# A change to a kernel

A Trainium2 kernel in raw Bass. Each change is traced through the code before it is run; then its result is given, and at the end why.

## The inputs

From the reference program:

~~~python
kernel_name = 'mk_gnn_ffn_d1_gnn_r8_9da367'
~~~

The reference program's inputs, by name, type and shape:

~~~text
x: float32 [6250, 256]
src: int32 [106250]
dst: int32 [106250]
L0_gnn_W1: float32 [256, 256]
L0_gnn_al1: float32 [4, 64]
L0_gnn_ar1: float32 [4, 64]
L0_gnn_b1: float32 [256]
L0_gnn_W2: float32 [256, 256]
L0_gnn_al2: float32 [4, 64]
L0_gnn_ar2: float32 [4, 64]
L0_gnn_b2: float32 [256]
L0_ffn_W_gat: float32 [256, 16]
L0_ffn_att_src: float32 [4, 4]
L0_ffn_att_dst: float32 [4, 4]
L0_ffn_b_gat: float32 [16]
L0_ffn_ln_gamma: float32 [16]
L0_ffn_ln_beta: float32 [16]
L0_ffn_W1: float32 [4, 256, 512]
L0_ffn_b1: float32 [4, 512]
L0_ffn_W2: float32 [4, 512, 256]
L0_ffn_b2: float32 [4, 256]
L0_ffn_edge_index: int32 [2, 131072]
~~~

## The kernel

This version passes the check below. Parts that the changes do not touch are left out, as marked.

~~~python
import concourse.bass as bass
from concourse import mybir
from contextlib import ExitStack
FP = mybir.dt.float32
BF = mybir.dt.bfloat16
I32 = mybir.dt.int32
U32 = mybir.dt.uint32
ALU = mybir.AluOpType
ACT = mybir.ActivationFunctionType
X = mybir.AxisListType.X
P = 128
NODES = 6250
TILES = 50
# ... lines 14 to 16 left out
HEADS = 4
# ... lines 18 to 25 left out
ROUNDS = 4
STEPS = 4
# ... lines 28 to 39 left out
RANK_TILES = 8
# ... lines 41 to 47 left out
def width(d):
    return HEADS * (d + 1)
class Line:
    def __init__(self, eng, sem, spare):
        self.eng, self.sem, self.spare, self.at, self.k, self.per = eng, sem, spare, 0, None, 0
    def put(self, ins):
        ins.then_inc(self.sem, 1)
        self.at += 1
        return self.at
    def need(self, mark):
        self.eng.wait_ge(self.sem, mark if self.k is None else self.k * self.per + mark)
    def __call__(self, ins):
        self.need(self.put(ins))
    def hold(self, ins):
        self(ins)
        self.eng.sem_inc(self.spare, 1)
    def enter(self, k, per):
        assert self.k is None
        self.k, self.per, self.base = k, per, self.at
# ... lines 67 to 69 left out
        self.at = self.base + self.per * trips if trips is not None else None
    def settle(self):
        self.need(self.at)
def build(nc, t, out):
    ctx = ExitStack()
    with ctx:
# ... lines 76 to 80 left out
        def S(name):
            if name not in sems:
                sems[name] = ctx.enter_context(nc.semaphore(name))
            return sems[name]
# ... lines 85 to 91 left out
        phase_of = {"gnn1": 0, "gnn2": 1, "ffn": 2}
        def bodies(eng, L):
            most = MAX_STEPS // STEPS - 1
            g = layers[L]["g"]
            n = eng.value_load(counts[g][0:1, 0:1], min_val=least_bodies[g], max_val=most)
            if L == "gnn1":
                return 0, n
            if L == "gnn2":
                return n, n
            return eng.value_load(counts["gnn"][0:1, 0:1], min_val=least_bodies["gnn"], max_val=most) * 2, n
# ... lines 102 to 120 left out
        def hold(eng, sem, value):
            eng.wait_ge(sem, value)
            eng.sem_inc(S("spare"), 1)
# ... lines 124 to 128 left out
        table = {"gnn1": dram("table1", [SLOTS + 1, width(64) + 4]),
                 "gnn2": dram("table2", [SLOTS + 1 + P, width(64) + 4]),
                 "ffn": dram("table3", [SLOTS + 1, width(4) + 4])}
# ... lines 132 to 134 left out
        big1 = sb("big1", [P, (TILES + 1) * width(64)])
# ... lines 136 to 149 left out
        before = sb("before", [P, P])
        ident = sb("ident", [P, P])
        upto = sb("upto", [P, P])
        zero_b = sb("zero_b", [P, P], BF)
# ... lines 154 to 168 left out
        sums_f = sb("sums_f", [P, (TILES + 1) * width(4)])
        gates = sb("gates", [P, TILES * EXPERTS])
        ring_all = sb("ring", [P, STEPS * ROUNDS * (width(64) + 4)])
        ring_cols = ROUNDS * (width(64) + 4)
        dummy_row = ring_all[0:1, 14 * DIM:14 * DIM + width(64) + 4]
        dummy_row_f = ring_all[0:1, 15 * DIM + 64:15 * DIM + 64 + width(4) + 4]
        ring = [ring_all[:, s * ring_cols:(s + 1) * ring_cols].rearrange("p (r w) -> p r w", r=ROUNDS) for s in range(STEPS)]
        TURN = 5
        hist_steps = [b * STEPS + s for b in range(TURN) for s in range(STEPS) if s or b == TURN - 1]
        HIST_TURNS = GROUPS["ffn"] // len(hist_steps)
        HIST_BODIES = HIST_TURNS * TURN
        assert HIST_TURNS * len(hist_steps) == GROUPS["ffn"] and len(hist_steps) % 2 == 0
        ORDER_BODIES = -(-(TILES // PLACE_TILES + 1) // STEPS)
        SORT_EARLY = 10
        SORT_BODIES = -(-(17 * 18 // 2 + 1) // (STEPS - 1)) - SORT_EARLY
# ... lines 184 to 189 stand in the diff
        zbuf = sb("zbuf", [P, ROUNDS, HEADS])
        tmax = sb("tmax", [P, HEADS])
        idx = [sb(f"idx{h}", [P, 2 * ROUNDS], I32) for h in range(2)]
        tid = [sb(f"tid{h}", [1, 8], I32) for h in range(2)]
        place = [sb(f"place{h}", [1, 8], I32) for h in range(2)]
# ... lines 195 to 199 left out
        row = [sb(f"row{i}", [P, width(64) + 4]) for i in range(2)]
        row_f = [sb(f"row_f{i}", [P, width(4) + 4]) for i in range(2)]
# ... lines 202 to 210 left out
        at = [0]
# ... lines 212 to 227 left out
        at[0] = junk_at
# ... lines 229 to 232 left out
        at[0] = junk_at
# ... lines 234 to 239 left out
        at[0] = junk_at
# ... lines 241 to 247 left out
        at[0] = max(ends + [at[0]])
# ... lines 249 to 256 left out
        at[0] = off_at
# ... lines 258 to 312 left out
        bank = [ctx.enter_context(nc.psum_tensor(f"bank{b}", [P, 512], FP)) for b in range(8)]
# ... lines 314 to 330 left out
        def _(sp):
            cst = S("constants_loaded")
            def constants_in():
# ... lines 334 to 339 left out
                with nc.allow_non_contiguous_dma(reason="16 columns per row, 16 KB in all"):
                    sp.dma_start(wgat[:, :, 0:16], t["L0_ffn_W_gat"].rearrange("(k p) n -> p k n", p=P)).then_inc(cst, 16)
                sp.dma_start(b2rows[:, :, :], t["L0_ffn_b2"].rearrange("(o e) n -> o e n", o=1)).then_inc(cst, 16)
                with nc.allow_non_contiguous_dma(reason="a bias column per hidden chunk, 8 KB in all"):
# ... lines 344 to 361 left out
            def steps_out(g):
                sp.wait_ge(S("list_counts_ready"), list_base(g, "counts_ready") + 1)
                windows = sp.value_load(counts[g][0:1, 2:3], min_val=1, max_val=MAX_STEPS // WINDOW)
                view = step_dram[g].rearrange("(w c p v) -> w p c v", c=4, p=P, v=4)
                with nc.allow_non_contiguous_dma(reason="16 bytes per step"):
                    with sp.Fori(0, windows) as k:
                        hold(sp, S(g + "_window"), k * 2 + 2)
                        sp.dma_start(view[bass.ds(k, 1), :, :, :].rearrange("w p c v -> (w p) c v"), step_out).then_inc(S(g + "_steps_out"), 16)
                        hold(sp, S(g + "_steps_out"), k * 16 + 16)
                        sp.sem_inc(S(g + "_step_out_free"), 1)
            def slots_out(g):
# ... lines 373 to 376 left out
                extras = sp.value_load(counts[g][0:1, 1:2], min_val=1, max_val=MOST_EXTRA)
                view = slot_dram[g].rearrange("(u p c) -> u p c", p=P, c=WIDE)
                with sp.Fori(0, extras) as k:
                    hold(sp, S(g + "_extra"), k * 2 + 2)
                    sp.dma_start(view[bass.ds(k + TILES, 1), :, :].rearrange("u p c -> (u p) c"), extra_rows).then_inc(S(g + "_extra_out"), 16)
# ... lines 382 to 384 left out
            def walk(L):
                c = layers[L]
                g = c["g"]
                at_four = slot_dram[g].rearrange("(n r) -> n r", r=ROUNDS)
                places = bass.AP(at_four.tensor, 0, [[ROUNDS, (UNITS - 1) * P * WIDE // ROUNDS + WIDE // ROUNDS], [WIDE, P], [1, ROUNDS]])
# ... lines 390 to 392 left out
                def load_sources(h):
                    for q in range(2):
                        v = sp.value_load(place[h][0:1, 4 * q + 1:4 * q + 2], min_val=0, max_val=DUMMY_UNIT * P * WIDE // ROUNDS + WIDE // ROUNDS - 1)
                        sp.dma_start(idx[h][:, q * ROUNDS:(q + 1) * ROUNDS], places[bass.ds(v, 1), :, :].rearrange("s p r -> (s p) r")).then_inc(S(f"walk_idx_in{h}"), 16)
                def load_tiles(h, s):
                    sp.dma_start(tid[h][:, :], pairs[s, :]).then_inc(S(f"walk_tid_in{h}"), 16)
                def due_tile(k):
                    hold(sp, S("walk_tid_in0"), (done + k) * 16 + 16 * (phase_of[L] + 1))
                    return sp.value_load(tid[0][0:1, 2:3], min_val=0, max_val=TILES)
                def load_x(k, q):
                    hold(sp, S("slot_x_used"), k + 1)
                    sp.dma_start(slot_x_got, x_ranked.rearrange("(n p) w -> n p w", p=P)[bass.ds(q, 1), :, :].rearrange("n p w -> (n p) w")).then_inc(S("slot_x_in"), 16)
                if L == "gnn2":
                    sp.wait_ge(S("gnn1_walked"), 1)
                done, n = bodies(sp, L)
# ... lines 408 to 410 left out
                for h in range(2):
                    hold(sp, S(f"walk_place_in{h}"), done * 16 + 16 * (2 * phase_of[L] + 1))
                    load_sources(h)
                    load_place(h, slice(2 + h, 3 + h))
                def load_outputs(j, q, kept):
# ... lines 416 to 418 left out
                    for h in range(2):
                        tile = slice(q, q + 1) if isinstance(q, int) else bass.ds(q, 1)
                        sp.dma_start(y_back[h], y_dram[tile, :, 2 * h * DIM:(2 * h + 2) * DIM].rearrange("t p n -> (t p) n")).then_inc(S("y_in"), 16)
                def body(k, kept=None):
                    for h in range(2):
                        for s in (2 * h, 2 * h + 1):
                            hold(sp, S(f"walk_rows_in{s}"), (done + k) * (16 * ROUNDS) + 16 * ROUNDS)
                        hold(sp, S(f"walk_place_in{h}"), (done + k) * 16 + 16 * (2 * phase_of[L] + 2))
                        load_sources(h)
                        load_place(h, bass.ds(2 * k + (4 + h), 1))
                        if L == "gnn2" and h == 0:
# ... lines 430 to 436 stand in the diff
                if L == "ffn":
                    load_outputs(0, TILES, 16)
                    with sp.Fori(0, TILES) as k:
                        body(k, k * 16 + 16)
                    with sp.Fori(0, n - TILES) as k:
                        body(k + TILES, 16 * TILES + 16)
# ... lines 443 to 446 left out
                if L == "gnn2":
                    load_x(n, due_tile(n))
                for h in range(2):
                    hold(sp, S(f"walk_idx_in{h}"), (done + n) * 32 + 32 * (phase_of[L] + 1))
                    hold(sp, S(f"walk_tid_in{h}"), (done + n) * 16 + 16 * (phase_of[L] + 1))
                    hold(sp, S(f"walk_place_in{h}"), (done + n) * 16 + 16 * (2 * phase_of[L] + 2))
# ... lines 453 to 467 left out
            walk("gnn1")
            walk("gnn2")
# ... lines 470 to 480 left out
        def _(pool):
# ... lines 482 to 487 left out
            line(pool.memset(big1[:, :], 0.0))
# ... lines 489 to 491 left out
            pool.dma_start(table["gnn2"][DUMMY:DUMMY + 1, 0:132], dummy_row[:, 0:132]).then_inc(tile_sem("out", 0), 16)
            pool.dma_start(table["gnn2"][DUMMY:DUMMY + 1, 132:264], dummy_row[:, 132:264]).then_inc(S("slot_out"), 16)
            pool.dma_start(table["ffn"][DUMMY:DUMMY + 1, :], dummy_row_f[:, :]).then_inc(tile_sem("out", 1), 16)
            def gather(tile, tab, index, sem):
                pool.indirect_dma_start(tile, None, tab, bass.IndirectOffsetOnAxis(ap=index.bitcast(U32), axis=0)).then_inc(sem, 16)
            def scatter(tab, index, tile, sem, bound=None):
                kw = {} if bound is None else dict(bounds_check=bound, oob_is_err=False)
                pool.indirect_dma_start(tab, bass.IndirectOffsetOnAxis(ap=index.bitcast(U32), axis=0), tile, None, **kw).then_inc(sem, 16)
# ... lines 500 to 514 left out
            def sources(g):
# ... lines 516 to 521 left out
                extras = pool.value_load(counts[g][0:1, 1:2], min_val=1, max_val=MOST_EXTRA)
# ... lines 523 to 525 left out
            def walk(L):
                c = layers[L]
                g = c["g"]
                done, n = bodies(pool, L)
                def gathers(k, written=None):
                    for s in range(STEPS):
                        if s == 1 and written is not None:
                            slot_write(done + written + 2 if L == "gnn2" else written + 1)
                        if s % 2 == 0:
                            hold(pool, S(f"walk_idx_in{s // 2}"), (done + k) * 32 + 32 * (phase_of[L] + 1))
                        hold(pool, S(f"walk_rows_free{s}"), done + k + (phase_of[L] + 1))
                        for r in range(ROUNDS):
                            gather(c["ring"][s][:, r, :], table[L], idx[s // 2][:, (s % 2) * ROUNDS + r:(s % 2) * ROUNDS + r + 1],
                                   S(f"walk_rows_in{s}"))
                def slot_write(k):
# ... lines 541 to 545 left out
                    scatter(table["gnn2"], gi[0][:, :], row[0][:, :], S("slot_out")) if L == "gnn1" else scatter(x2_dram, gi[0][:, :], row[0][:, 0:DIM], S("slot_out"))
# ... lines 547 to 552 left out
                if L == "ffn":
                    slot_write(pool.value_load(counts["ffn"][0:1, 3:4], min_val=1, max_val=MAX_STEPS // STEPS - 1))
# ... lines 555 to 557 left out
                else:
                    if L == "gnn1":
                        slot_write(pool.value_load(counts["gnn"][0:1, 3:4], min_val=1, max_val=MAX_STEPS // STEPS - 1))
# ... lines 561 to 563 left out
                    else:
                        for j in range(3):
                            slot_write(done + n + j)
                        hold(pool, S("slot_out"), (done + n) * 16 + 48)
            def tiles_loop(name, source, target, tiles_out, bound=None, ahead=2):
# ... lines 569 to 574 left out
                def write(k):
                    for i in range(2):
                        hold(pool, tile_sem("index", i), tile_base(name, "index") + (k + 1))
                        hold(pool, tile_sem("out_ready", i), tile_base(name, "out_ready") + (k + 1))
                        scatter(target, gi[i][:, :], tiles_out[i] if isinstance(tiles_out[i], bass.AP) else tiles_out[i][:, :],
# ... lines 580 to 602 left out
            walk("gnn1")
            walk("gnn2")
            sources("ffn")
            tiles_loop("projf", x2_dram[0:SLOTS, :], table["ffn"], row_f)
            walk("ffn")
        @block.scalar
        def _(act):
# ... lines 610 to 622 stand in the diff
                    act.wait_ge(tile_sem("var", i), tile_base(name, "var") + (k + 1))
                    act.activation(rstd[i][:, 0:1], mv[i][:, 1:2], ACT.Sqrt, bias=eps_col[:, :]).then_inc(tile_sem("std", i), 1)
            def copies(name, k):
                for i in range(2):
                    hold(act, tile_sem("T", i), tile_base(name, "T") + (k + 1))
                    act.activation(xnT[i][:, :, :], bank[i][:, 0:DIM].rearrange("p (k n) -> p k n", k=2), ACT.Copy).then_inc(tile_sem("T_copied", i), 1)
                    if name == "projf":
                        act.activation(big2[:, bass.ds(k * 512 + i * DIM, DIM)], bank[i][:, 0:DIM], ACT.Copy).then_inc(S("expert_in_kept"), 1)
# ... lines 631 to 640 left out
            def copies1(k):
                for i in range(2):
                    hold(act, tile_sem("T", i), k + 1)
                    act.activation(xnT[i][:, :, :], bank[i][:, 0:DIM].rearrange("p (k n) -> p k n", k=2), ACT.Copy).then_inc(tile_sem("T_copied", i), 1)
                for i in range(2):
                    hold(act, tile_sem("feat", i), k + 1)
                    hold(act, S(f"rows1_out{i}"), k * 16 + 16)
                    w = width(64)
                    act.activation(row[i][:, 0:w].rearrange("p (h d) -> p h d", h=HEADS)[:, :, 0:64], bank[2 + i][:, 0:DIM].rearrange("p (h d) -> p h d", h=HEADS), ACT.Copy)
                    act.activation(row[i][:, w:w + 4], bank[2 + i][:, DIM:DIM + 4], ACT.Copy)
                    act.activation(packed[:, bass.ds(2 * k + i, 1), 4:8].bitcast(FP), bank[2 + i][:, DIM + 4:DIM + 8].unsqueeze(1), ACT.Copy).then_inc(S(f"rows1_read{i}"), 1)
                    hold(act, S(f"rows1_read{i}"), k + 2)
                    act.dma_start(table["gnn1"][0:SLOTS, :].rearrange("(n p) w -> n p w", p=P)[bass.ds(2 * k + i, 1), :, :].rearrange("n p w -> (n p) w"), row[i][:, :]).then_inc(S(f"rows1_out{i}"), 16)
            act.wait_ge(S("consts"), 1)
            act.dma_start(table["gnn1"][DUMMY:DUMMY + 1, :], dummy_row[:, :]).then_inc(S("rows1_out0"), 16)
# ... lines 656 to 672 left out
            def slot_exps(k):
                hold(act, S("slot_neg"), k + 1)
                act.activation(slot_neg, slot_neg, ACT.Exp).then_inc(S("slot_exp"), 1)
            def slot_turns(k):
                hold(act, S("slot_turned"), k + 1)
                act.activation(slot_xT, turned_ps.rearrange("p (k n) -> p k n", k=2), ACT.Copy).then_inc(S("slot_turned_in"), 1)
            def slot_rows(k):
                hold(act, S("slot_next"), k + 1)
                hold(act, S("slot_out"), k * 16 + 16)
                w = width(64)
                act.activation(row[0][:, 0:w].rearrange("p (h d) -> p h d", h=HEADS)[:, :, 0:64], next_ps[:, 0:DIM].rearrange("p (h d) -> p h d", h=HEADS), ACT.Copy)
                act.activation(row[0][:, w:w + 4], next_ps[:, DIM:DIM + 4], ACT.Copy)
                act.activation(slot_er, next_ps[:, DIM + 4:DIM + 8], ACT.Copy).then_inc(S("slot_row"), 1)
            act.sem_inc(S("slot_row"), 1)
# ... lines 687 to 697 stand in the diff
            slot_rows(n)
            walk("gnn2")
            projection("projf", roots)
            done, n = bodies(act, "ffn")
            act.sem_inc(S("gelued"), EXPERTS)
            act.sem_inc(S("y_kept"), EXPERTS)
# ... lines 704 to 710 left out
            def keep(k, e):
                act.wait_ge(S("expert_out"), k * EXPERTS + (e + 1 + EXPERTS))
                act.activation(y_keep[e // 2][:, (e % 2) * DIM:(e % 2 + 1) * DIM], bank[4 + e][:, 0:DIM], ACT.Copy).then_inc(S("y_kept"), 1)
            def store(k, h):
                act.wait_ge(S("y_kept"), k * EXPERTS + (2 * h + 2 + EXPERTS))
                act.dma_start(y_dram[bass.ds(k, 1), :, 2 * h * DIM:(2 * h + 2) * DIM].rearrange("t p n -> (t p) n"), y_keep[h]).then_inc(S(f"y_out{h}"), 16)
# ... lines 717 to 726 left out
            def tile(k, first=False):
                for e in range(EXPERTS):
                    hidden(k, e)
                probabilities(done + k, 0, eprob)
# ... lines 731 to 733 left out
                probabilities(done + k, 1, eprob)
                mix_exps(k)
                keep(k, 0)
                probabilities(done + k, 2, eprob)
                keep(k, 1)
                store(k, 0)
                probabilities(done + k, 3, eprob)
# ... lines 741 to 747 left out
            with act.Fori(0, n - TILES) as k:
                for s in range(STEPS):
                    probabilities(done + (k + TILES), s, eprob)
# ... lines 751 to 757 left out
        def _(pe):
            pe.wait_ge(S("consts"), 1)
            def hist_edge(first):
                return pe.matmul(hist_ps, zero_b[:, :], zero_b[:, 0:TILES], start=first, stop=not first, skip_group_check=True)
# ... lines 762 to 766 left out
            def ranks(g):
# ... lines 768 to 772 left out
                for q in range(RANK_CHUNKS):
                    tiles = slice(q * RANK_TILES, min(TILES, (q + 1) * RANK_TILES))
                    cols = (tiles.stop - tiles.start) * CLASSES
                    if q > 1:
                        pe.wait_ge(S("list_place_read"), list_base(g, "place_read") + q - 1)
                    to = bank[6 + q % 2][:, 0:cols]
                    pe.matmul(to, before_b[:, :], of_class[:, tiles, :], start=True, stop=False)
                    pe.matmul(to, ones_b[0:TILES, :], ahead[0:TILES, tiles, :], start=False, stop=True).then_inc(S("list_placed_ps"), 1)
# ... lines 781 to 796 left out
            def steps(g):
                pe.wait_ge(S("list_for_pe"), list_mark(g, "degr_ready"))
                pe.transpose(bank[5][0:TILES, 0:P], degr, ident[:, :]).then_inc(S("list_from_pe"), 1)
# ... lines 800 to 804 left out
                windows = pe.value_load(counts[g][0:1, 2:3], min_val=1, max_val=MAX_STEPS // WINDOW)
# ... lines 806 to 808 left out
                        m = pe.matmul(bank[5][:, 2 * P + 4 * c:2 * P + 4 * c + 4], passed[0:TILES, c * P:(c + 1) * P], weights[0:TILES, :], start=True, stop=True)
                    m.then_inc(S(g + "_looked"), 1)
            def walk(L):
                done, n = bodies(pe, L)
                w = width(64)
                def step(b, s):
# ... lines 815 to 822 stand in the diff
                        m = pe.transpose(turned_ps[:, h * P:(h + 1) * P], slot_x[:, h * P:(h + 1) * P], ident[:, :])
                    m.then_inc(S("slot_turned"), 1)
                def slot_product(k):
                    pe.wait_ge(S("slot_turned_in"), k + 1)
                    pe.wait_ge(S("slot_row"), k + 1)
                    for h in range(2):
                        m = pe.matmul(next_ps, slot_xT[:, h, :], wpair[:, 1, h, :], start=(h == 0), stop=(h == 1))
                    m.then_inc(S("slot_next"), 1)
                if L == "gnn1":
                    hist_edge(True)
                    with pe.Fori(0, HIST_TURNS) as k:
                        for t in range(TURN * STEPS):
                            b, s = k * TURN + t // STEPS, t % STEPS
# ... lines 836 to 847 left out
                    for k in range(HIST_BODIES, HIST_BODIES + ORDER_BODIES):
                        for s in range(STEPS):
# ... lines 850 to 855 left out
                    with pe.Fori(0, n - (HIST_BODIES + ORDER_BODIES)) as k:
                        for s in range(STEPS):
# ... lines 858 to 864 left out
                else:
                    with pe.Fori(0, n) as k:
                        for s in range(STEPS):
                            step(done + k, s)
            def project(name, w, cols):
                def transposes(k):
                    for i in range(2):
                        pe.wait_ge(tile_sem("xn", i), tile_base(name, "xn") + (k + 1))
                        for h in range(2):
                            m = pe.transpose(bank[i][:, h * P:(h + 1) * P], xn[i][:, h * P:(h + 1) * P], ident[:, :])
# ... lines 875 to 891 left out
            def turn1(k, i):
                for h in range(2):
                    m = pe.transpose(bank[i][:, h * P:(h + 1) * P], big2[:, (2 * k + i) * DIM + h * P:(2 * k + i) * DIM + (h + 1) * P], ident[:, :])
# ... lines 895 to 922 left out
            steps("ffn")
# ... lines 924 to 955 left out
        def _(dve):
# ... lines 957 to 992 left out
            def one_hots(g, i, k, dst_lo, dst_hi, sem):
                c = bass.ds((2 * k + i) * CHUNKS, CHUNKS)
                for to, value, n in ((dst_lo[i], lo_b, P), (dst_hi[i], hi_b, TILES)):
                    shape = [P, CHUNKS // NEAR, n, NEAR]
                    V.tensor_tensor(to, iota_b[:, 0:n, :].unsqueeze(1).to_broadcast(shape),
                                    value[:, c].rearrange("p (j u) -> p j u", u=NEAR).unsqueeze(2).to_broadcast(shape), ALU.is_equal).then_inc(sem, 1)
# ... lines 999 to 1028 left out
            def ranks(g):
                n = slice(0, TILES)
                dve.wait_ge(S("list_from_pe"), list_mark(g, "class_sums"))
                total, now, then = sum_c
# ... lines 1033 to 1041 left out
                for a in range(0, TILES, half_tiles):
                    part = slice(a, a + half_tiles)
# ... lines 1044 to 1047 left out
                for q in range(RANK_CHUNKS):
                    tiles = slice(q * RANK_TILES, min(TILES, (q + 1) * RANK_TILES))
# ... lines 1050 to 1275 left out
            def walk(L):
                nonlocal line
                c = layers[L]
                g, d, sums, rg = c["g"], c["d"], c["sums"], c["ring"]
# ... lines 1280 to 1282 left out
                done, n = bodies(dve, L)
                mine = Line(dve, S(L + "_line"), S("spare"))
                on_pe = L != "ffn"
                probs = prob_ps if on_pe else eprob
                if on_pe:
                    dve.sem_inc(S("walk_added"), 2)
                if L == "gnn2":
                    dve.sem_inc(S("slot_x_used"), 1)
                def mix_stats(q, mine):
# ... lines 1292 to 1295 left out
                    mine(V.tensor_tensor(mix_agg.rearrange("p (h e) -> p h e", h=HEADS), sv[:, :, 0:4], mix_den.unsqueeze(2).to_broadcast([P, HEADS, EXPERTS]), ALU.mult))
# ... lines 1297 to 1299 left out
                def mix_scores(j, mine):
                    hold(dve, S("gat_from_act"), j * 2 + 1)
                    mine(V.reciprocal(rstd[0][:, 1:2], rstd[0][:, 0:1]))
                    mine(V.tensor_scalar(mix_agg, mix_agg, mv[0][:, 0:1], rstd[0][:, 1:2], ALU.subtract, ALU.mult))
                    mine(V.tensor_tensor(mix_agg, mix_agg, small[:, 3, :], ALU.mult))
                    mine(V.tensor_tensor(mix_agg, mix_agg, small[:, 4, :], ALU.add))
                    mine(V.tensor_reduce(mix_sc, mix_agg.rearrange("p (h e) -> p e h", h=HEADS), X, ALU.add))
                    mine(V.tensor_scalar(mix_sc, mix_sc, 0.25, None, ALU.mult))
                def mix_order(mine):
                    four = lambda v: v.rearrange("p (e j) -> p e j", j=EXPERTS)
                    other = mix_sc.unsqueeze(1).to_broadcast([P, EXPERTS, EXPERTS])
                    own = mix_sc.unsqueeze(2).to_broadcast([P, EXPERTS, EXPERTS])
                    mine.put(V.tensor_tensor(four(mix_more), other, own, ALU.is_gt))
                    mine(V.tensor_tensor(four(mix_same), other, own, ALU.is_equal))
                    mine(V.tensor_tensor(mix_same, mix_same, mix_lower, ALU.mult))
# ... lines 1315 to 1317 left out
                    V.tensor_tensor(mix_sc, mix_sc, mix_one.to_broadcast([P, EXPERTS]), ALU.subtract).then_inc(S("gat_for_act"), 1)
                def mix_gates(j, mine):
                    hold(dve, S("gat_from_act"), j * 2 + 2)
                    mine(V.scalar_tensor_tensor(mix_gate, mix_count, 2.0, mix_exp, ALU.is_lt, ALU.mult))
                    mine(V.tensor_reduce(mix_one, mix_gate, X, ALU.add))
                    mine(V.reciprocal(mix_one, mix_one))
                    mine(V.tensor_tensor(mix_gate, mix_gate, mix_one.to_broadcast([P, EXPERTS]), ALU.mult))
                def mix_outputs(j, mine):
                    hold(dve, S("y_in"), j * 32 + 32)
                    for e in range(EXPERTS - 1):
                        mine(V.scalar_tensor_tensor(yacc, y_back[e // 2][:, (e % 2) * DIM:(e % 2 + 1) * DIM], mix_gate[:, e:e + 1], yacc if e else y_kept_x, ALU.mult, ALU.add))
                    hold(dve, S("mix_out"), j * 16 + 16)
                    mine(V.tensor_copy(gi[0][:, :], gi_in[0][:, :]))
                    V.scalar_tensor_tensor(yout, y_back[1][:, DIM:2 * DIM], mix_gate[:, 3:4], yacc, ALU.mult, ALU.add).then_inc(S("mix_ready"), 1)
                    hold(dve, S("mix_ready"), j + 1)
                    dve.sem_inc(S("y_used"), 1)
                def mix_keep(q, mine):
                    at = (lambda w: slice(q * w, (q + 1) * w)) if isinstance(q, int) else (lambda w: bass.ds(q * w, w))
                    mine.put(V.tensor_copy(gi_in[0][:, :], home[:, at(1)]))
                    mine(V.tensor_copy(y_kept_x, big1[:, at(DIM)]))
# ... lines 1338 to 1349 left out
                    line(V.tensor_copy(home[:, 0:TILES], nodes["ffn"][:, 0:TILES, 0]))
# ... lines 1351 to 1356 left out
                def last_slot(k, s, q, mine):
                    at = (lambda w: slice(q * w, (q + 1) * w)) if isinstance(q, int) else (lambda w: bass.ds(q * w, w))
                    if s == 0:
                        sv = sums[:, at(w)].rearrange("p (h d) -> p h d", h=HEADS)
                        mine(V.scalar_tensor_tensor(rstd[0][:, :].unsqueeze(2), sv[:, :, 64:65], 0.0, sv[:, :, 64:65], ALU.is_le, ALU.add))
                        mine(V.reciprocal(rstd[0][:, :], rstd[0][:, :]))
                        mine(V.tensor_tensor(slot_x.rearrange("p (h d) -> p h d", h=HEADS), sv[:, :, 0:64], rstd[0][:, :].unsqueeze(2).to_broadcast([P, HEADS, 64]), ALU.mult))
                        mine(V.tensor_tensor(slot_x, slot_x, big2[:, at(DIM)], ALU.add))
                        V.tensor_scalar(slot_neg, slot_x, 0.0, None, ALU.min).then_inc(S("slot_neg"), 1)
                    if s == 1:
                        dve.wait_ge(S("slot_exp"), done + k + 2)
                        mine(V.scalar_tensor_tensor(slot_x, slot_neg, -1.0, slot_x, ALU.add, ALU.max))
                    if s == 2:
                        hold(dve, S("slot_out"), (done + k) * 16 + 32)
# ... lines 1371 to 1376 left out
                def slot(k, s, q, mine):
                    if L == "gnn2":
# ... lines 1379 to 1381 left out
                    at = (lambda w: slice(q * w, (q + 1) * w)) if isinstance(q, int) else (lambda w: bass.ds(q * w, w))
                    if s == 0:
                        sv = sums[:, at(w)].rearrange("p (h d) -> p h d", h=HEADS)
                        mine(V.scalar_tensor_tensor(rstd[0][:, :].unsqueeze(2), sv[:, :, 64:65], 0.0, sv[:, :, 64:65], ALU.is_le, ALU.add))
                        mine(V.reciprocal(rstd[0][:, :], rstd[0][:, :]))
                        mine(V.tensor_tensor(slot_x.rearrange("p (h d) -> p h d", h=HEADS), sv[:, :, 0:64], rstd[0][:, :].unsqueeze(2).to_broadcast([P, HEADS, 64]), ALU.mult))
                        mine(V.tensor_tensor(slot_x, slot_x, vecs[:, 2, :], ALU.add))
                        V.tensor_scalar(slot_neg, slot_x, 0.0, None, ALU.min).then_inc(S("slot_neg"), 1)
                    if s == 1:
                        dve.wait_ge(S("slot_exp"), k + 1)
                        V.scalar_tensor_tensor(slot_x, slot_neg, -1.0, slot_x, ALU.add, ALU.max).then_inc(S("slot_xn"), 1)
                    if s == 2:
                        hold(dve, S("slot_out"), k * 16 + 16)
                        mine.put(V.tensor_copy(gi[0][:, :], home[:, at(1)]))
                        mine.put(V.tensor_copy(sums[:, at(w)], zero_b[:, 0:1].to_broadcast([P, w])))
                        dve.wait_ge(S("slot_xn"), k + 1)
                        mine(V.tensor_tensor(big2[:, at(DIM)], slot_x, vecs[:, 5, :], ALU.add))
                    if s == 3:
                        dve.wait_ge(S("slot_row"), k + 2)
                        mine(V.tensor_copy(er[:, at(HEADS)], slot_er))
                        dve.sem_inc(S("slot_index"), 1)
                def body(bodies_here, beside=None):
                    tiles = {}
                    finished = {}
                    steps = len(bodies_here) * STEPS
                    def place_of(t):
                        return bodies_here[t // STEPS], t % STEPS
                    def score(t):
                        k, s = place_of(t)
                        if s % 2 == 0:
                            hold(dve, S(f"walk_tid_in{s // 2}"), (done + k) * 16 + 16 * (phase_of[L] + 1))
                            for q in range(2):
                                tiles[t + q] = dve.value_load(tid[s // 2][0:1, 4 * q:4 * q + 1], min_val=0, max_val=TILES)
                            if s == 0:
                                finished[t // STEPS] = dve.value_load(tid[0][0:1, 2:3], min_val=0, max_val=TILES)
                            dve.sem_inc(S(f"walk_tid_read{s // 2}"), 1)
                        hc = bass.ds(tiles[t] * HEADS, HEADS)
                        dve.wait_ge(S(f"walk_rows_in{s}"), (done + k) * (16 * ROUNDS) + 16 * ROUNDS)
                        m = mine.put(V.tensor_tensor(zbuf[:, :, :], rg[s][:, :, w:w + 4], er[:, hc].unsqueeze(1).to_broadcast([P, ROUNDS, HEADS]), ALU.add))
                        yield
                        mine.need(m)
                        m = mine.put(V.scalar_tensor_tensor(zbuf[:, :, :], zbuf[:, :, :], 0.2, zbuf[:, :, :], ALU.mult, ALU.max))
                        yield
                        mine.need(m)
                        m = mine.put(V.tensor_reduce(tmax[:, :], zbuf[:, :, :].rearrange("p r h -> p h r"), X, ALU.max))
                        yield
                        mine.need(m)
                        m = mine.put(V.tensor_tensor(tmax[:, :], tmax[:, :], top[:, hc], ALU.max))
                        yield
                        mine.need(m)
                        mine.put(V.tensor_tensor(escore[s][:, 0:ROUNDS, :], zbuf[:, :, :], tmax[:, :].unsqueeze(1).to_broadcast([P, ROUNDS, HEADS]), ALU.subtract))
                        V.tensor_tensor(escore[s][:, ROUNDS, :], top[:, hc], tmax[:, :], ALU.subtract).then_inc(S(f"walk_scores{s}"), 1)
                        yield
                        dve.wait_ge(S(f"walk_scores{s}"), done + k + 1)
                        mine.put(V.tensor_tensor(top[:, hc], tmax[:, :], tmax[:, :], ALU.max))
                    def weigh(t):
                        k, s = place_of(t)
                        dve.wait_ge(S(f"walk_probs{s}"), done + k + 1)
                        pr = prod[s % 2][:, :, 0:w].rearrange("p r (h d) -> p r h d", h=HEADS)
                        V.tensor_tensor(pr, rg[s][:, :, 0:w].rearrange("p r (h d) -> p r h d", h=HEADS),
                                        probs[s][:, 0:ROUNDS, :].unsqueeze(3).to_broadcast([P, ROUNDS, HEADS, d + 1]), ALU.mult).then_inc(S(f"walk_rows_free{s}"), 1)
                    def total(t):
# ... lines 1444 to 1456 stand in the diff
                        mine.need(m)
                        m = mine.put(V.tensor_tensor(total(t), total(t), part_sum[:, 0:w], ALU.add))
                        mine.need(m)
                        return None
                    for _ in score(0):
                        pass
                    scaled = None
                    for t in range(steps):
                        nxt = score(t + 1) if t + 1 < steps else iter(())
                        if beside is not None and t:
                            beside(t - 1)
                        if t:
                            slot(*place_of(t - 1), finished[(t - 1) // STEPS], mine)
                        next(nxt, None)
# ... lines 1471 to 1477 stand in the diff
                        else:
                            next(nxt, None)
                        scaled = rescale(t)
                        for _ in nxt:
                            pass
                        if not on_pe:
                            mine.need(scaled)
                            add(t)
# ... lines 1486 to 1496 stand in the diff
                        mine.enter(k, TURN * per)
                        def one_hot(t):
                            if t in hist_steps:
                                group = hist_steps.index(t)
                                hist_group("ffn", k * (len(hist_steps) // 2) + group // 2, group % 2)
# ... lines 1502 to 1509 left out
                    for k in range(0, SORT_EARLY, TURN):
                        body([HIST_BODIES + ORDER_BODIES + k + b for b in range(TURN)], lambda t: next(ffn_sort[0], None) if t % STEPS else None)
                    at = HIST_BODIES + ORDER_BODIES + SORT_EARLY
                if L == "gnn2":
                    for k in range(0, SORT_BODIES, TURN):
                        body(list(range(k, min(k + TURN, SORT_BODIES))), lambda t: next(ffn_sort[0], None) if t % STEPS else None)
                    at = SORT_BODIES
                with dve.Fori(0, n - at if at else n) as k:
                    mine.enter(k, per)
                    body([k + at if at else k])
                    mine.leave(None)
                if on_pe:
                    for s in range(STEPS):
                        slot(n, s, TILES - 1, line)
                else:
                    for s in range(STEPS):
# ... lines 1526 to 1530 left out
            def index(name, g, k, i):
                hold(dve, tile_sem("out", i), tile_base(name, "out") + k * 16)
                line.hold(V.tensor_copy(gi[i][:, :], nodes[g][:, bass.ds(2 * k + i, 1), 0]))
# ... lines 1534 to 1537 left out
            def index_in(name, g, k, i, first=False):
                c = slice(i, i + 1) if first else bass.ds(2 * k + (2 + i), 1)
                V.tensor_copy(gi_in[i][:, :], nodes[g][:, c, 0]).then_inc(tile_sem("index_in", i), 1)
            def norm(name, g, k, i):
# ... lines 1542 to 1544 left out
                line.need(m)
# ... lines 1546 to 1548 left out
                if name == "projf":
                    line.put(V.tensor_tensor(big1[:, bass.ds((2 * k + i) * DIM, DIM)], xt[i], xt[i], ALU.max))
# ... lines 1551 to 1556 left out
                line.need(m)
                V.tensor_scalar(xn[i], xt[i], mv[i][:, 0:1], rstd[i][:, 1:2], ALU.subtract, ALU.mult).then_inc(tile_sem("xn", i), 1)
# ... lines 1559 to 1561 left out
            def rows(name, L, k, i):
                c = layers[L]
                d = c["d"]
                w = width(d)
                n = HEADS * d
                r = c["row"][i]
                hc = bass.ds((2 * k + i) * HEADS, HEADS)
# ... lines 1569 to 1576 left out
                line.need(e)
                if name == "projf":
                    m = line.put(V.tensor_tensor(zbuf[:, i, :], r[:, w:w + 4], er[:, hc], ALU.add))
                    yield True
                    line.need(m)
                    line.put(V.scalar_tensor_tensor(top[:, hc], zbuf[:, i, :], 0.2, zbuf[:, i, :], ALU.mult, ALU.max))
                    dve.wait_ge(tile_sem("out_ready", i), tile_base(name, "out_ready") + k + 1)
                    line.put(V.tensor_tensor(sums_f[:, bass.ds((2 * k + i) * w, w)], r[:, 0:w], r[:, 0:w], ALU.max))
            def later(turns, part):
                for _ in range(turns):
                    yield True
                yield from part
            def projection(name, L, front, per, turns):
                by_turns([front(0, i) for i in range(2)])
                with dve.Fori(0, PAIRS - 1) as k:
                    line.enter(k, per)
# ... lines 1593 to 1603 left out
            def fold(w, vec, cols, at):
                n = HEADS * cols
                part = folds[:, 0:2 * n].rearrange("p (k n) -> p k n", k=2)
# ... lines 1607 to 1667 left out
            steps("ffn")
# ... lines 1669 to 1701 left out
~~~

## The check

Each version is built for the chip and then run in the instruction-level simulator with its race detector on. The run must end, and the outputs must be finite and agree with the reference within bounds. A version can fail by a data race, a semaphore race, a deadlock, NaN or inf, wrong values, a read of memory that it has not written, or a refusal by the build. The simulator fills memory that was never written with NaN and refuses most reads of bytes that still belong to an earlier tile.

## Change 1, to the kernel above

~~~diff
--- before.py
+++ after.py
@@ -184,6 +184,7 @@
         least_bodies = {"gnn": max(HIST_BODIES + ORDER_BODIES + SORT_EARLY, SORT_BODIES) + 1, "ffn": TILES + 1}
         prod_all = sb("prod", [P, 2, ROUNDS, width(64)])
         prod = [prod_all[:, i, :, :] for i in range(2)]
+        scaled_sums = [sums_f[:, i * width(64):(i + 1) * width(64)] for i in range(2)]
         part_sum = sb("part_sum", [P, width(64)])
         escore = [sb(f"escore{s}", [P, ROUNDS + 1, HEADS]) for s in range(STEPS)]
         eprob = [sb(f"eprob{s}", [P, ROUNDS + 1, HEADS]) for s in range(STEPS)]
@@ -430,7 +431,7 @@
                             load_x(k, due_tile(k))
                         if L == "ffn" and h == 0:
                             finished = due_tile(k)
-                        hold(sp, S(f"walk_tid_read{h}"), done + k + 1)
+                        hold(sp, S(f"walk_tid_read{h}"), done * 2 + k + 1 if L == "ffn" else (done + k) * 2 + 2)
                         load_tiles(h, bass.ds(2 * k + (2 + h), 1))
                     if L == "ffn":
                         load_outputs(k + 1, finished, kept)
@@ -610,13 +611,28 @@
             def probabilities(b, s, to=prob_ps):
                 act.wait_ge(S(f"walk_scores{s}"), b + 1)
                 act.activation(to[s][:, :, :], escore[s][:, :, :], ACT.Exp).then_inc(S(f"walk_probs{s}"), 1)
+            def tiles_of(L, b, h):
+                hold(act, S(f"walk_tid_in{h}"), b * 16 + 16 * (phase_of[L] + 1))
+                tiles = [act.value_load(tid[h][0:1, 4 * q:4 * q + 1], min_val=0, max_val=TILES) for q in range(2 - h)]
+                act.sem_inc(S(f"walk_tid_read{h}"), 1)
+                return tiles
+            def added(b, s, tile):
+                w = width(64)
+                hold(act, S("walk_summed"), b * STEPS + (s + 1))
+                act.activation(big1[:, bass.ds(tile * w, w)], bank[s % 2][:, 0:w], ACT.Copy).then_inc(S("walk_added"), 1)
             def walk(L):
                 done, n = bodies(act, L)
                 with act.Fori(0, n) as k:
-                    for s in range(STEPS):
-                        probabilities(done + k, s)
-                        if s == 1:
-                            slot_exps(done + k + 1)
+                    probabilities(done + k, 0)
+                    tiles = tiles_of(L, done + k, 0)
+                    probabilities(done + k, 1)
+                    added(done + k, 0, tiles[0])
+                    slot_exps(done + k + 1)
+                    probabilities(done + k, 2)
+                    added(done + k, 1, tiles[1])
+                    tiles = tiles_of(L, done + k, 1)
+                    probabilities(done + k, 3)
+                    added(done + k, 2, tiles[0])
                 slot_exps(done + n + 1)
             def roots(name, k):
                 for i in range(2):
@@ -687,11 +703,16 @@
             _, n = bodies(act, "gnn1")
             with act.Fori(0, n) as k:
                 probabilities(k, 0)
+                tiles = tiles_of("gnn1", k, 0)
                 probabilities(k, 1)
+                added(k, 0, tiles[0])
                 slot_exps(k)
                 probabilities(k, 2)
+                added(k, 1, tiles[1])
+                tiles = tiles_of("gnn1", k, 1)
                 slot_turns(k)
                 probabilities(k, 3)
+                added(k, 2, tiles[0])
                 slot_rows(k)
             slot_exps(n)
             slot_turns(n)
@@ -815,8 +836,9 @@
                     pe.wait_ge(S(f"walk_rows_free{s}"), b + (phase_of[L] + 2))
                     pe.wait_ge(S("walk_added"), b * STEPS + (s + 1 + 2 * phase_of[L]))
                     for r in range(ROUNDS):
-                        m = pe.matmul(bank[s % 2][:, 0:w], ident[:, :], prod[s % 2][:, r, :], start=(r == 0), stop=(r == ROUNDS - 1))
-                    m.then_inc(S("walk_summed"), 1)
+                        pe.matmul(bank[s % 2][:, 0:w], ident[:, :], prod[s % 2][:, r, :], start=(r == 0), stop=False)
+                    pe.wait_ge(S("walk_scaled"), b * STEPS + (s + 1))
+                    pe.matmul(bank[s % 2][:, 0:w], ident[:, :], scaled_sums[s % 2], start=False, stop=True).then_inc(S("walk_summed"), 1)
                 def slot_turn(k):
                     pe.wait_ge(S("slot_xn"), k + 1)
                     for h in range(2):
@@ -1444,13 +1466,17 @@
                         return sums[:, bass.ds(tiles[t] * w, w)]
                     def rescale(t):
                         tot = total(t).rearrange("p (h d) -> p h d", h=HEADS)
+                        if on_pe:
+                            to = scaled_sums[t % 2].rearrange("p (h d) -> p h d", h=HEADS)
+                            V.tensor_tensor(to, tot, probs[t % STEPS][:, ROUNDS, :].unsqueeze(2).to_broadcast([P, HEADS, d + 1]), ALU.mult).then_inc(S("walk_scaled"), 1)
+                            return None
                         return mine.put(V.tensor_tensor(tot, tot, probs[t % STEPS][:, ROUNDS, :].unsqueeze(2).to_broadcast([P, HEADS, d + 1]), ALU.mult))
                     def add(t):
                         k, s = place_of(t)
                         if on_pe:
-                            dve.wait_ge(S("walk_summed"), (done + k) * STEPS + (s + 1))
-                            part = bank[s % 2][:, 0:w]
-                            V.tensor_tensor(total(t), total(t), part, ALU.add).then_inc(S("walk_added"), 1)
+                            if s == STEPS - 1:
+                                hold(dve, S("walk_summed"), (done + k) * STEPS + (s + 1))
+                                V.tensor_copy(total(t), bank[s % 2][:, 0:w]).then_inc(S("walk_added"), 1)
                             return (S("walk_added"), (done + k) * STEPS + (s + 1 + 2 * (phase_of[L] + 1)))
                         dve.wait_ge(S(f"walk_rows_free{s}"), done + k + (phase_of[L] + 2))
                         m = mine.put(V.tensor_reduce(part_sum[:, 0:w], prod[s % 2][:, :, 0:w].rearrange("p r w -> p w r"), X, ALU.add))
@@ -1471,7 +1497,6 @@
                         weigh(t)
                         next(nxt, None)
                         if t and on_pe:
-                            mine.need(scaled)
                             sem, value = add(t - 1)
                             next(nxt, None)
                             dve.wait_ge(sem, value)
@@ -1486,11 +1511,10 @@
                     if beside is not None:
                         beside(steps - 1)
                     if on_pe:
-                        mine.need(scaled)
                         sem, value = add(steps - 1)
                         hold(dve, sem, value)
                     slot(*place_of(steps - 1), finished[(steps - 1) // STEPS], mine)
-                per = (7 if on_pe else 9) * STEPS + {"gnn1": 8, "gnn2": 6, "ffn": 27}[L]
+                per = (6 if on_pe else 9) * STEPS + {"gnn1": 8, "gnn2": 6, "ffn": 27}[L]
                 at = 0
                 if L == "gnn1":
                     with dve.Fori(0, HIST_TURNS) as k:
~~~

### Trace

1. The diff, hunk by hunk.
 - `scaled_sums`: two 260-column views of `sums_f`, columns 0:260 and 260:520.
 - SP `walk`: new threshold on `walk_tid_read{h}`.
 - ACT: `tiles_of` (reads `tid[h]`, increments `walk_tid_read`), `added` (bank[s % 2] to `big1`, increments `walk_added`), and new bodies in `walk`.
 - ACT gnn1 loop: the same calls between the slot work.
 - PE `step`: a fifth matmul on `scaled_sums`, after a wait on `walk_scaled`.
 - DVE `rescale` and `add`: the scaled total goes to `scaled_sums`, and only step 3 is copied back by DVE.
 - DVE: two `mine.need(scaled)` removed.
 - DVE: `per` goes from 7 to 6 per step.

2. Bounds and contents of `scaled_sums`. `sums_f` has 51*20 = 1020 columns, so 520 fits and no space is added. `rescale` writes all 260 columns before `walk_scaled` rises, and PE reads after that. Does ffn data already sit there? Its printed writer is the `projf` rows code, 20 columns per tile for tiles 0..49, which covers 0:1000 after both gnn walks on the same DVE. That overwrites 0:520. By then the last gnn2 PE read is over, since DVE held `walk_summed` for the last step. Whether some scratch of the omitted lines lives in `sums_f` is not shown.

3. Thresholds on `walk_tid_read`. In gnn1, body 0 gets one increment from DVE and one from ACT, and SP waits for 0*2+2 = 2. In the last body SP waits for 2n. gnn2 starts at done = n and waits for 2n+2. At ffn, done = 2n, so the count is 4n = done*2, and body k adds one from DVE: `done * 2 + k + 1`. All match. Could DVE increment for body k+1 before ACT does for k? Body k+1's tid load is issued only after SP's wait for both reads of k, and DVE holds `walk_tid_in`. The increments cannot mix.

4. Indices. tid[0] serves steps 0 and 1, and tid[1] steps 2 and 3, with the tile at column 4q. `range(2 - h)` gives two tiles for h=0 and one for h=1, which are those of steps 0, 1, 2. `tile * w + w` is at most 51*260, the width of `big1`.

5. `walk_added` with two incrementing engines. DVE adds 2 at the start. Global step N on PE needs N+1, so adds 0..N-2. Step 3 of body 0 needs 4: adds 0 and 1. Could DVE's add 3 come before ACT's add 2? In `body`, at t=3 `add(2)` returns the value 0*4+3+2 = 5, DVE waits for 5 and only then issues `rescale(3)`. PE's last matmul of step 3 waits for `walk_scaled` 4, so add 3 follows add 2. In the next body `rescale(4)` comes after the wait for 6, so ACT's add 4 follows DVE's add 3. The increments form one chain. gnn2: 4n+2+2 = 4n+4 is present and PE's first step needs 4n+3. It closes.

6. Buffer reuse. `scaled_sums[t % 2]` and `prod[t % 2]` are rewritten at t+2. At t+1 DVE waited for add(t), which follows `walk_summed` and so PE's reads. bank[t % 2] is restarted by PE at t+2 after `walk_added` covers add(t). At most one engine is in each of bank 0 and bank 1 at a time; ACT reads bank 0 for s=2 before PE's last write of s=3 in bank 1. The Trainium skill on PSUM names same-bank access by two engines a collision, and this chain excludes it for these accesses.

7. Accumulation. Four matmuls with start on r=0, then the fifth with `stop=True`, all into one bank and 260 fp32 columns (1040 bytes, inside 2 KiB). No other PE matmul comes between. The start clears that bank only. The result is products plus scaled total, the same sum as before. The operand is SBUF fp32 with fp32 `ident`, as `prod` is. DVE's `rescale` has one input from SBUF and one from PSUM, with output in SBUF.

8. Consecutive steps on one tile. `rescale(t)` reads total(t) after DVE waited on add(t-1), so it sees ACT's write. ACT's later overwrite of total(t) comes after `walk_scaled`, a completion increment of that read. The removed `mine.need(scaled)` guarded an in-place write that no longer exists.

9. Line counts. `score` puts six; old `rescale` was the seventh. For gnn now 6*4 plus slot: s0 four, s2 three, s3 one = 8. For ffn six, one rescale and two in `add` = 9. `per` agrees.

10. Deadlock, gnn1 body. ACT: prob 0, tid, prob 1, added 0. Prob 1 needs scores1, which DVE finishes at t=0 after `rescale(0)` without waiting on adds. Added 0 needs PE step 0, whose `walk_scaled` 1 is already issued. DVE at t=1 does the slot part s=0, weighs 1, waits for add 0. ACT's `slot_exps(k)` follows added 0, and DVE needs it only at t=2. Prob 2 needs scores2 from t=1; DVE at t=2 waits for added 1, which ACT does before `slot_turns`. At t=3 DVE needs probs3, after `slot_turns`, which needs PE's `slot_turn`. Where PE places it is left out; in the passing code it must come before step 3 finishes, or prob 3 could not run. `rescale(2)` needs only added 1. Added 2 precedes `slot_rows(k)`, and DVE waits for `slot_row` only at the next body or later. No cycle in the printed lines.

11. SP. Its wait on tid_read 1 now depends on ACT after added 1, which needs rows of body k. Those indices were loaded a body earlier, so SP does not wait on itself. In gnn2 `slot_exps(done+k+1)` waits for `slot_neg` done+k+2, given at t=1, as before.

12. Slot code against ACT writes. At t=1 DVE reads sums[q], and at t=3 gnn1 zeroes it, while ACT may be writing the tile of step 0 or 2. For a real q the tile is finished and its adds were waited for. Could q = TILES meet a padding step whose tile is also TILES? That would be an unordered pair on the dummy columns of `big1`. It needs a body with no finished tile plus padding steps. The list layout that decides this is left out. The call `slot(n, s, TILES - 1)` after the loop shows a single last tile and one finish per body. Padding in bodies that each finish a tile gives a real q. The suspicion stays open, with no printed line that makes it happen.

13. Values. `big1` is zeroed by Pool's memset, so the dummy total starts finite. The identity matmul mixes partitions, so a NaN total would spread, but gnn1's slot zeroes finished tiles and every total is finite in the passing version.

14. Weighing. Counts, parity, reuse and order all close. The riskiest new access is ACT's write of `big1` beside DVE's reads, closed by DVE's `dve.wait_ge(sem, value)` before `rescale(t)`. The remaining doubts are the dummy tile in step 12 and the unseen use of `sums_f`. The forecast is a pass.

Verdict before the run: it passes the check (chance of passing: 77 in 100).

### Result

The version failed with a data race.

~~~text
RaceCondition: Single-core race (core 0)
WRITE(big1) without proper synchronization with prior op WRITE(big1) which is DVE instruction #4199, but this WRITE is only synchronized with DVE instructions through #4196.
Prior Instruction I-13415 : DVE TensorCopy out=[dt.float32@big1_set:R[DVE_tmp_13291][[13260, 128], [1, 260]]] in=[dt.bfloat16@zero_b_set:[[128, 128], [0, 260]]]  update:S[gnn1_line]++1
Current Instruction I-3251 : ACT Activation out=[dt.float32@big1_set:R[Activation_tmp_3249][[13260, 128], [1, 260]]] in=[dt.float32@bank0_set:[[512, 128], [1, 260]], 0, 1, 0] func=ActivationFunctionType.Copy  update:S[walk_added]++1
~~~

## Trying a fix

Step 12 left this open. #4199 is gnn1's `zero_b` copy into `sums`; ACT's bank0 write is likely `added(k, 2, tiles[0])` on the same dummy tile, covered only through #4196. `slot` must first wait for that add; step 0's reads need the same.

~~~diff
--- before.py
+++ after.py
@@ -1493,4 +1493,6 @@
                             beside(t - 1)
                         if t:
+                            if on_pe and (t - 1) % 2 == 0:
+                                hold(dve, *add(t - 1))
                             slot(*place_of(t - 1), finished[(t - 1) // STEPS], mine)
                         next(nxt, None)
~~~

For steps 0 and 2 `add` issues no DVE instruction, so the patch only waits for ACT's write before `slot` reads or zeroes. ACT's adds 0 and 2 need scores 1 and 3, already issued, and no later slot part, so no cycle is visible. Line counts stay the same. Left-out PE order and any hidden use of `sums_f` remain the risks; a pass is likelier than not. Chance of passing: 76 in 100.

The patched version passed the check.

The run confirms that waiting for ACT's add ahead of `slot` removes the reported race; it was not run on a chip. The wait is a real order, so it cures that fault. `bank0` in the message leaves steps 0 and 2; the zeroing comes after DVE's wait for add 0 of its body and before the `rescale` that the next body's add 0 needs, so the reported write is add 2 of the same body. The patch added both waits at once, so "need the same" is unproven. That both tiles are the dummy rests on the left-out list layout. `weigh(1)` and `weigh(3)` no longer overlap those adds.

## Why change 1 failed

Two writes of the same bytes by different engines need a synchronized order; the message gives this rule. Before the change DVE made both writes, and `mine(...)` on `big2` waited for the zeroing before the sum was issued. If the overlap is only the dummy tile, either order leaves scratch values there and a chip would likely not be harmed; the printed code does not settle this.

The trace in hindsight. Step 12 reached the right pair, "at t=3 gnn1 zeroes it, while ACT may be writing the tile of step 0 or 2", then left it open because no printed line forced equal tiles, and step 14 turned that into a pass. Both loads, for `tiles` and for `finished`, allow `max_val=TILES`, and `big1` has TILES + 1 columns of tiles, so the dummy overlap was allowed. The call `slot(n, s, TILES - 1, line)` shows only that tile `TILES - 1` is handled after the loop; it does not show "one finish per body", as step 12 took it to. The order was printed: `slot(...)` stands ahead of `add(t - 1)`.

In that sentence of step 12, step 0 belongs to the read at t=1 and step 2 to the zeroing at t=3: by t=3 `add(0)` had been waited for. Step 14's closing line, the wait before `rescale(t)`, comes after the slot write and cannot order it.

Step 9's slot count of 8 is gnn1's alone: `per` has 6 for gnn2, whose slot lines are partly left out.

Step 10 is false in one detail: at the end of each `body` call the closing `slot(*place_of(steps - 1), ...)` waits for `slot_row` k + 2 in the same body, not "only at the next body or later". ACT's `slot_rows(k)` comes after added 2, which does not wait for that slot part, so this adds no cycle. The patched version's earlier wait for added 2 leaves that unchanged.

To carry over. When a read-modify-write moves from one engine to another, list every other access that can touch the same bytes, including clears of a dummy tile, and check that a chain of semaphore waits orders each one with the moved access, since the old engine's queue and its own waits no longer do.
